# A change to a kernel

A Trainium2 kernel in raw Bass. Each change is traced through the code before it is run; then its result is given, and at the end why.

## The inputs

From the reference program:

~~~python
kernel_name = 'mk_sandwich_d1_jaxref_r4_669de5'
~~~

The reference program's inputs, by name, type and shape:

~~~text
L0_attn_x: float32 [1, 4096, 256]
L0_attn_w_qkv: float32 [256, 768]
L0_attn_b_qkv: float32 [768]
L0_attn_w_proj: float32 [256, 256]
L0_attn_b_proj: float32 [256]
L0_ffn_q_proj_w: float32 [128, 256]
L0_ffn_router_w: float32 [48, 128]
L0_ffn_aux_keys: float32 [1024, 128]
L0_ffn_aux_values: float32 [1024, 256]
L0_ffn_reliability_mask: float32 [1024]
L0_ffn_unc_w1: float32 [64, 256]
L0_ffn_unc_b1: float32 [64]
L0_ffn_unc_w2: float32 [1, 64]
L0_ffn_unc_b2: float32 [1]
L0_ffn_gate_w1: float32 []
L0_ffn_gate_bias: float32 []
~~~

## The kernel

This version passes the check below. Parts that the changes do not touch are left out, as marked.

~~~python
from contextlib import ExitStack
import concourse.bass as bass
from concourse import mybir
F32 = mybir.dt.float32
BF16 = mybir.dt.bfloat16
F32R = mybir.dt.float32r
ALU = mybir.AluOpType
ACT = mybir.ActivationFunctionType
AX = mybir.AxisListType
P = 128
CH = 512
EPS = 1e-5
NB = 2
HALF = 64
# ... lines 15 to 18 left out
def sandwich_kernel(nc, x, w_qkv, b_qkv, w_proj, b_proj, q_proj_w, router_w, aux_keys, aux_values,
                    reliability_mask, unc_w1, unc_b1, unc_w2, unc_b2, gate_w1, gate_bias, out):
    _, T, C = x.shape
    H = 16
    D = C // H
    NT = T // P
    NC = T // CH
    TPC = CH // P
    CC = C // P
    BOT = q_proj_w.shape[0]
    RD = router_w.shape[0]
    N = aux_keys.shape[0]
    NV = N // P
    F1 = unc_w1.shape[0]
    SCALE = float(D) ** -0.5
    RSQ = float(RD) ** -0.5
    ROWS = 3 * D
    MROW = 2 * D
    MROWS = 3
    LOADS = 2 * len(SLOT_ROW)
    KG = NT // 2
# ... lines 40 to 46 stand in the diff
    x_t = x[0].rearrange("(t p) c -> p t c", p=P)
    out_t = out[0].rearrange("(t p) c -> p t c", p=P)
    parts_dram = nc.dram_tensor("qk_parts", (2, 2, C, T), F32, kind="Internal").ap()
    with ExitStack() as ctx:
        def sb(name, shape, dt=F32):
            return ctx.enter_context(nc.sbuf_tensor(name, shape, dt))
        def sem(name):
            return ctx.enter_context(nc.semaphore(name))
        ps = ctx.enter_context(nc.psum_tensor("ps", [P, 8, CH], F32))
# ... lines 56 to 62 stand in the diff
        k_stack = sb("k_stack", [P, NB, T], F32R)
        q_raw = nc.alloc_sbuf_tensor_at("q_raw", [P, NB * T], F32, offset=q_at)
        k_raw = nc.alloc_sbuf_tensor_at("k_raw", [P, NB * T], F32, offset=k_at)
        qk_part = nc.alloc_sbuf_tensor_at("qk_part", [P, 4, 2, CH], F32, offset=q_at)
        v_head = sb("v_head", [P, NB, NT, 32])
        aT = sb("aT", [P, CC, CH])
        o_sb = sb("o_sb", [P, CH])
        ident = sb("ident", [P, P])
        ident_bf = sb("ident_bf", [P, P], BF16)
        sel = sb("sel", [P, 2 * (D + 1)])
        stats = sb("stats", [P, TPC, 6])
# ... lines 74 to 80 stand in the diff
        nm_rest = sb("nm_rest", [P, 2, TPC])
        nm_parts = sb("nm_parts", [P, TPC, MROWS], BF16)
        rinv = sb("rinv", [P, TPC, 2])
        lead = sb("lead", [P, 1])
        v_rows = v_all[:, :].rearrange("p (t c) -> p t c", c=C)
        xn = work[:, 0:1024].rearrange("p (t c) -> p t c", t=TPC)
        wqkv = work[:, 2048:3584].rearrange("p (k n) -> p k n", k=CC)
        qk_f32 = k_raw[:, 0:4 * CH].rearrange("p (g t) -> p g t", g=4)
        bv = work[:, 3584:4096].rearrange("p (a c) -> p a c", a=2)
# ... lines 90 to 96 stand in the diff
        hT = work[:, 4096:5120].rearrange("p (k t) -> p k t", k=CC)
        queryT = work[:, 5120:5632]
        rqT = work[:, 5632:6144]
        g1T = work[:, 6144:6656]
        o2 = [work[:, 1024 * b:1024 * (b + 1)].rearrange("p (t c) -> p t c", t=TPC) for b in range(4)]
        res = [work[:, 1024 * (b + 4):1024 * (b + 5)].rearrange("p (t c) -> p t c", t=TPC) for b in range(2)]
        picked_flat = [q_raw[:, 1024 * (b + 2):1024 * (b + 3)] for b in range(2)]
        wts_flat = [k_raw[:, 1024 * b:1024 * (b + 1)] for b in range(2)]
        picked = [v.rearrange("p (a n) -> p a n", a=2) for v in picked_flat]
        wts = [v.rearrange("p (a n) -> p a n", a=2) for v in wts_flat]
        sc_bank = [4, 6]
        values = k_raw[:, 4096:6144].rearrange("p (v c) -> p v c", v=NV)
        rkT = k_raw[:, 6144:7168]
        wproj = k_raw[:, 7168:7680].rearrange("p (k n) -> p k n", k=CC)
        bproj = k_raw[:, 7680:8192].rearrange("p (a c) -> p a c", a=2)
        keys = q_raw[:, 4096:5120].rearrange("p (v c) -> p v c", v=NV)
        keysT = q_raw[:, 5120:6144]
        qpw = q_raw[:, 6144:6400]
        qpT = q_raw[:, 6400:6656].rearrange("p (k n) -> p k n", k=CC)
        routw = q_raw[:, 6656:6784]
        routT = q_raw[:, 6784:6784 + RD]
        u1w = q_raw[:, 6848:7104]
        u1T = q_raw[:, 7104:7232].rearrange("p (k n) -> p k n", k=CC)
        ones = q_raw[:, 7232:7360]
        small = q_raw[:, 7360:7424]
        u1b, u2w, u2b, gw, gb = (small[:, i:i + 1] for i in range(5))
        lvs, lvm, lvr = (small[:, i:i + 1] for i in range(5, 8))
        nbias, wsum, wrec = (small[:, i:i + TPC] for i in range(8, 8 + 3 * TPC, TPC))
        lv, learned, gate, gtmp = (q_raw[:, i:i + NT] for i in range(7424, 7424 + 4 * NT, NT))
# ... lines 126 to 131 stand in the diff
        def agg_tile(n):
            return attn_h[:, :, bass.ds(n, 1), :].rearrange("p h a d -> p (h a) d")
        x_in = [sem(f"x_in{c}") for c in range(3)]
        wqkv_in = sem("wqkv_in")
        w_in = sem("w_in")
        primed = sem("primed")
        consts = sem("consts")
        st_own = sem("st_own")
        st_done = sem("st_done")
        rstd_own = sem("rstd_own")
        rstd_done = sem("rstd_done")
        pool_own = sem("pool_own")
        xn_ready = sem("xn_ready")
        t_ready = sem("t_ready")
# ... lines 146 to 153 left out
        v_evac = sem("v_evac")
# ... lines 155 to 157 left out
        exp_done = sem("exp_done")
        m_ready = sem("m_ready")
        max_used = sem("max_used")
        negmax_ready = sem("negmax_ready")
        nmparts_ready = sem("nmparts_ready")
        vhead_ready = sem("vhead_ready")
        pv_done = sem("pv_done")
        o_evac = sem("o_evac")
        comb_ready = sem("comb_ready")
        rinv_done = sem("rinv_done")
        comb_used = sem("comb_used")
        mrow_ready = sem("mrow_ready")
        mrow_done = sem("mrow_done")
# ... lines 171 to 184 left out
        y_evac = sem("y_evac")
# ... lines 186 to 204 left out
        wT_psum = sem("wT_psum")
        wT_ready = sem("wT_ready")
        agg_psum = sem("agg_psum")
        agg_ready = sem("agg_ready")
        lv_ready = sem("lv_ready")
        lv_own = sem("lv_own")
        lvt_ready = sem("lvt_ready")
        g_own = sem("g_own")
        g_e = sem("g_e")
        g_a = sem("g_a")
        o_own = sem("o_own")
        o_var = sem("o_var")
        o_rs = sem("o_rs")
        o_pow = sem("o_pow")
# ... lines 219 to 225 stand in the diff
                  wT_psum: 2}
        block = ctx.enter_context(nc.Block())
        @block.sync
        def _(sp):
            for c in range(NC):
                sp.dma_start(x_sb[:, TPC * c:TPC * (c + 1), :], x_t[:, TPC * c:TPC * (c + 1), :]).then_inc(x_in[min(c, 2)], 16)
            with sp.Fori(0, NC) as c:
                for g in range(4):
                    sp.wait_ge(split_done, c * 4 + (g + 1 + CREDIT[split_done]))
                    dst = parts_dram[g // 2, :, (g % 2) * P:(g % 2 + 1) * P, bass.ds(c * CH, CH)]
                    sp.dma_start(dst.rearrange("r f t -> f r t"), qk_part[:, g, :, :]).then_inc(parts_out[g], 16)
            for g in range(4):
                sp.wait_ge(parts_out[g], 16 * (NC + 1))
            def load_stack(h, b):
                for row, pq, pk in zip(SLOT_ROW, SLOT_Q, SLOT_K):
                    for stack, qk, part in ((k_stack, 1, pk), (q_stack, 0, pq)):
                        sp.dma_start(stack[row:row + D, b, 0:T].bitcast(F32), parts_dram[qk, part, bass.ds(h * D, D), :]
# ... lines 243 to 245 left out
            with sp.Fori(1, H // NB) as r:
                for u in range(NB):
                    sp.wait_ge(pv_done, r * (NB * PAIRS * KG) + ((u - 1) * PAIRS * KG + CREDIT[pv_done]))
                    load_stack(r * NB + u, 1 - u)
            sp.wait_ge(pv_done, (ITS - PAIRS) * KG + CREDIT[pv_done])
# ... lines 251 to 268 left out
            with sp.Fori(0, NC // 2) as c2:
                for b in range(2):
                    sp.wait_ge(res_ready, c2 * 2 + (b + 1 + CREDIT[res_ready]))
                    sp.dma_start(out_t[:, bass.ds(c2 * (2 * TPC) + b * TPC, TPC), :], res[b]).then_inc(out_done[b], 16)
# ... lines 273 to 275 left out
        def _(pool):
# ... lines 277 to 286 left out
            pool.tensor_copy(ident_bf[:], ident[:]).then_inc(consts, 1)
# ... lines 288 to 302 left out
            with pool.Fori(0, NC) as c:
                x_powers(c)
            pool.memset(sel[:], 0.0).then_inc(consts, 1)
            pool.memset(o_sb[:], 1.0).then_inc(consts, 1)
            pool.memset(v_head[:], 0.0).then_inc(consts, 1)
            pool.wait_ge(consts, 7)
            pool.memset(v_head[:, :, :, D], 1.0).then_inc(consts, 1)
            pool.wait_ge(consts, 8)
            for j in range(4):
                half = sel[:, (j // 2) * (D + 1):(j // 2 + 1) * (D + 1)]
                pool.affine_select(out=half, in_=half, compare_op=ALU.not_equal, fill=1.0, base=-32 * j,
                                   pattern=[[-1, D + 1]], channel_multiplier=1).then_inc(consts, 1)
                pool.wait_ge(consts, 9 + j)
            pool.wait_ge(split_done, 4 * NC + CREDIT[split_done])
            pool.memset(k_stack[MROW:MROW + D, :, :].bitcast(F32), 1.0).then_inc(rows_set, 1)
            for g in range(4):
                pool.wait_ge(parts_out[g], 16 * (NC + 1))
            pool.memset(q_stack[MROW:MROW + D, :, :].bitcast(F32), 0.0).then_inc(rows_set, 1)
            pool.wait_ge(rows_set, 2)
            def copy_v(h, b):
                pool.tensor_copy(v_head[:, b, :, 0:D], v_rows[:, :, bass.ds(h * D, D)]).then_inc(vhead_ready, 1)
            with pool.Fori(0, NC) as c:
                for j in range(2):
                    pool.wait_ge(v_evac, c * 2 + (j + 1 + CREDIT[v_evac]))
                    pair = v_rows[:, bass.ds(c * TPC + 2 * j, 2), :]
# ... lines 328 to 330 left out
            def split_max(mi):
                pool.wait_ge(negmax_ready, mi + 1 + CREDIT[negmax_ready])
                pool.wait_ge(mrow_ready, mi + CREDIT[mrow_ready])
                pool.sem_inc(pool_passed, 1)
                pool.tensor_copy(nm_parts[:, :, 0], negmax[:, :]).then_inc(pool_own, 1)
                pool.wait_ge(pool_own, mi * 4 + 1)
                pool.tensor_tensor(nm_rest[:, 0, :], negmax[:, :], nm_parts[:, :, 0], ALU.subtract).then_inc(pool_own, 1)
                pool.wait_ge(pool_own, mi * 4 + 2)
                pool.sem_inc(pool_passed, 1)
                pool.tensor_copy(nm_parts[:, :, 1], nm_rest[:, 0, :]).then_inc(pool_own, 1)
                pool.wait_ge(pool_own, mi * 4 + 3)
                pool.tensor_tensor(nm_rest[:, 1, :], nm_rest[:, 0, :], nm_parts[:, :, 1], ALU.subtract).then_inc(pool_own, 1)
                pool.wait_ge(pool_own, mi * 4 + 4)
                pool.sem_inc(pool_passed, 1)
                pool.tensor_copy(nm_parts[:, :, 2], nm_rest[:, 1, :]).then_inc(nmparts_ready, 1)
            with pool.Fori(0, AHEAD) as c:
                split_max(c)
            def next_head(h, b):
                pool.wait_ge(pv_done, h * (PAIRS * KG) + CREDIT[pv_done])
                pool.sem_inc(pool_passed, 1)
                copy_v(h + 1, 1 - b)
                with pool.Fori(0, NC) as c:
                    split_max(h * NC + c + AHEAD)
            with pool.Fori(0, H // NB - 1) as r:
                next_head(r * NB, 1)
                next_head(r * NB + 1, 0)
            next_head(H - 2, 1)
            pool.wait_ge(pv_done, (ITS - PAIRS) * KG + CREDIT[pv_done])
            pool.memset(rkT, 0.0).then_inc(w3_init, 1)
            pool.memset(ones, 1.0).then_inc(w3_init, 1)
            with pool.Fori(H * NC - NC + AHEAD, H * NC) as c:
                split_max(c)
            def stage_attn(c):
                pool.wait_ge(aT_psum, c + CREDIT[aT_psum])
                pool.sem_inc(pool_passed, 1)
                for i in range(TPC):
                    last = pool.tensor_copy(stage_a[:, i, :].rearrange("p (h d) -> p h d", h=H),
                                            attn_h[:, :, bass.ds(c * TPC + i, 1), :].rearrange("p h a d -> p (h a) d"))
# ... lines 369 to 373 left out
            pool.wait_ge(comb_used, ITS - PAIRS + 2 + CREDIT[comb_used])
# ... lines 375 to 377 left out
            pool.wait_ge(comb_used, ITS + 1 + CREDIT[comb_used])
# ... lines 379 to 383 left out
            with pool.Fori(1, NC - 2) as c:
# ... lines 385 to 396 left out
            def add_result(c, b, out_count):
# ... lines 398 to 400 left out
                pool.tensor_tensor(res[b % 2], o2[b], x_sb[:, bass.ds(c * TPC, TPC), :], ALU.add).then_inc(res_ready, 1)
            result_powers(0, 0)
            with pool.Fori(0, NC // 4 - 1) as c4:
# ... lines 404 to 412 left out
        def _(act):
            act.wait_ge(primed, 1)
            act.activation(lead[:, :], ident[:, 0:1], ACT.Copy)
            def move_xnT(c):
                act.wait_ge(t_ready, c + 1)
                act.activation(xnT[:, bass.ds(c, 1), :, :].rearrange("p a k t -> p (a k) t"), ps[:, 0:2, :],
                               ACT.Copy).then_inc(xnT_ready, 1)
# ... lines 420 to 429 left out
            with act.Fori(0, NC - 1) as c:
# ... lines 431 to 436 left out
            def copy_xnT(c, b):
                act.wait_ge(v_ready, c * 2 + (CREDIT[v_ready] - 2))
                act.activation(v_src[b], xnT[:, bass.ds(c, 1), :, :].rearrange("p a k t -> p (a k) t"),
                               ACT.Copy).then_inc(vsrc_ready, 1)
            def evacuate_v(c):
                for j in range(2):
                    act.wait_ge(v_ready, c * 2 + (j + 1 + CREDIT[v_ready]))
                    act.activation(v_rows[:, bass.ds(c * TPC + 2 * j, 2), :],
                                   ps[:, 4 + j, :].rearrange("p (a c) -> p a c", a=2), ACT.Copy).then_inc(v_evac, 1)
            copy_xnT(0, 0)
            with act.Fori(0, NC // 2 - 1) as c2:
                for b in range(2):
                    copy_xnT(c2 * 2 + (b + 1), 1 - b)
                    evacuate_v(c2 * 2 + b)
# ... lines 451 to 490 stand in the diff
                attend(h * PAIRS + (PAIRS - 1), (1 - b, 0))
            with act.Fori(0, H // NB - 1) as r:
                attend_head(r * NB, 1)
                attend_head(r * NB + 1, 0)
# ... lines 495 to 501 stand in the diff
                act.wait_ge(agg_psum, n + CREDIT[agg_psum])
                act.activation(wT2, ps[:, 0:2, :], ACT.Copy).then_inc(wT_ready, 1)
            def exponentials(c, i):
                n = c * TPC + i
                act.wait_ge(picked_ready, n + 1)
                act.wait_ge(wT_psum, n - 1 + CREDIT[wT_psum])
                act.activation(wts[i % 2], ps[:, sc_bank[i % 2]:sc_bank[i % 2] + 2, :], ACT.Exp,
                               bias=nbias[:, i:i + 1], scale=RSQ).then_inc(e_ready, 1)
            def stage_block(c):
                act.wait_ge(h_ready, c + 1)
                act.wait_ge(hT_psum, c + CREDIT[hT_psum])
                act.activation(stage_h, v_rows[:, bass.ds(c * TPC, TPC), :], ACT.Copy).then_inc(stage_h_ready, 1)
            def ffn_chunk(c, two_ahead, one_ahead=True):
                act.wait_ge(hT_psum, c + 1 + CREDIT[hT_psum])
                act.activation(hT, ps[:, 0:2, :], ACT.Copy).then_inc(hT_ready, 1)
                act.wait_ge(qy_psum, c + 1)
                act.activation(queryT, ps[:, 4, :], ACT.Copy).then_inc(qy_ready, 1)
                act.wait_ge(rq_psum, c + 1)
                act.activation(rqT[0:RD, :], ps[0:RD, 6, :], ACT.Copy).then_inc(rq_ready, 1)
# ... lines 521 to 532 left out
            with act.Fori(0, NC - 2) as c:
# ... lines 534 to 536 left out
            act.activation(lv, hvar[:, :], ACT.Ln, bias=1.0).then_inc(lv_ready, 1)
            act.wait_ge(g_own, 3)
            act.activation(gtmp, learned, ACT.Exp, scale=-1.0).then_inc(g_e, 1)
            act.wait_ge(g_a, 1)
            act.activation(gtmp, gate, ACT.Exp, scale=-1.0).then_inc(g_e, 1)
            with act.Fori(0, NC // 4) as c4:
                for b in range(4):
                    act.wait_ge(o_rs, c4 * 4 + (b + 1))
                    for i in range(TPC):
                        last = act.activation(o2[b][:, i, :], o2[b][:, i, :], ACT.Identity,
                                              bias=o_shift[:, b, i:i + 1], scale=o_rstd[:, b, i:i + 1])
                    last.then_inc(z_ready, 1)
        @block.vector
        def _(dve):
# ... lines 551 to 560 left out
            def x_tile(c, i):
                return x_sb[:, bass.ds(c * TPC + i, 1), :].rearrange("p a c -> p (a c)")
# ... lines 563 to 577 left out
            dve.wait_ge(x_in[1], 16)
            x_stats(1)
            def x_chunk(c, stats_ahead):
                dve.wait_ge(t_ready, c + 1)
                norm_chunk(c + 1)
                split(c, 0)
                split(c, 1)
                if stats_ahead:
                    dve.wait_ge(x_in[2], 16 * (NC - 2))
                    x_stats(c + 2)
                split(c, 2)
                split(c, 3)
            with dve.Fori(0, NC - 2) as c:
                x_chunk(c, True)
# ... lines 592 to 599 stand in the diff
                dve.wait_ge(rinv_done, it + 1)
# ... lines 601 to 616 stand in the diff
                        dve.tensor_reduce(negmax[:, :], partial[:, :, :], AX.X, ALU.max,
                                          negate=True).then_inc(negmax_ready, 1)
            def h_tile(c, i):
                return v_rows[:, bass.ds(c * TPC + i, 1), :].rearrange("p a c -> p (a c)")
            def project_out(c):
                for j in range(2):
                    dve.wait_ge(y_psum, c * 2 + (j + 1 + CREDIT[y_psum]))
                    dve.tensor_tensor(v_rows[:, bass.ds(c * TPC + 2 * j, 2), :], ps[:, 2 + j, :].rearrange("p (a c) -> p a c", a=2),
                                      bproj, ALU.add).then_inc(y_evac, 1)
            def projected_stats(c):
                dve.wait_ge(y_evac, c * 2 + (2 + CREDIT[y_evac]))
                tile_stats(lambda i: h_tile(c, i), c * 7, y_own).then_inc(var_ready, 1)
            def add_block(c):
                dve.wait_ge(rs_ready, c * 2 + 1)
# ... lines 631 to 635 left out
                xc = x_sb[:, bass.ds(c * TPC, TPC), :]
                dve.tensor_tensor(xc, xc, v_rows[:, bass.ds(c * TPC, TPC), :], ALU.add).then_inc(y_own, 1)
# ... lines 638 to 646 left out
            def norm_stats(c):
# ... lines 648 to 650 left out
                dve.tensor_copy(hvar[:, bass.ds(c * TPC, TPC)], mv[:, 0:TPC, 1]).then_inc(y_own, 1)
# ... lines 652 to 670 left out
            def keep_agg(c, i):
# ... lines 672 to 674 left out
                dve.tensor_scalar(agg_tile(n), ps[:, 2 + i % 2, 0:C].rearrange("p (h d) -> p h d", h=H),
                                  wrec[:, i:i + 1], None, ALU.mult).then_inc(agg_ready, 1)
            def ffn_chunk(c, ahead):
                take_top(c, 0)
                if ahead:
                    project_out(c + 1)
                weigh(c, 0)
                dve.wait_ge(l_psum, c + 1)
                dve.tensor_copy(learned[:, bass.ds(c * TPC, TPC)], ps[:, 3, 0:TPC]).then_inc(l_ready, 1)
                take_top(c, 1)
                if ahead:
# ... lines 686 to 688 left out
                keep_agg(c, 0)
                if ahead:
                    add_block(c + 1)
                weigh(c, 2)
                take_top(c, 3)
                keep_agg(c, 1)
                if ahead:
                    block_stats(c + 1)
                weigh(c, 3)
                if ahead:
                    norm_block(c + 1)
                keep_agg(c, 2)
                if ahead:
# ... lines 702 to 713 stand in the diff
                (routT, ps[:, 2, 2 * P:2 * P + RD]),
                (u1T, ps[:, 2, 3 * P:4 * P].rearrange("p (k n) -> p k n", k=CC)),
            )):
                if n == 0:
                    dve.wait_ge(w3_t, 1)
                dve.tensor_copy(dst, src).then_inc(w3_e, 1)
            dve.tensor_scalar(rkT[MASKROW:MASKROW + 1, :], rkT[MASKROW:MASKROW + 1, :], float(RD) ** 0.5, None,
# ... lines 721 to 733 stand in the diff
            def step(sem_, n, ins):
                ins.then_inc(sem_, 1)
                dve.wait_ge(sem_, n)
            dve.wait_ge(lv_ready, 1)
            dve.reduce_sum(lvs, lv, axis=AX.X).then_inc(lv_own, 1)
            dve.tensor_scalar(learned, learned, u2b, None, ALU.add).then_inc(g_own, 1)
            dve.wait_ge(lvt_ready, 1)
            dve.tensor_scalar(lvm, ps[:, 2, 0:1], 1.0 / T, 1e-6, ALU.mult, ALU.add).then_inc(g_own, 1)
            dve.wait_ge(g_own, 2)
            dve.reciprocal(lvr, lvm).then_inc(g_own, 1)
            dve.wait_ge(g_own, 3)
            dve.tensor_scalar(lv, lv, lvr, 0.5, ALU.mult, ALU.mult).then_inc(g_own, 1)
            dve.wait_ge(g_e, 1)
# ... lines 747 to 760 left out
            with dve.Fori(0, NC // 4) as c4:
                for b in range(4):
# ... lines 763 to 765 left out
                    for i in range(TPC):
                        n = c * TPC + i
                        last = dve.scalar_tensor_tensor(
                            out=o2[b][:, i, :].rearrange("p (h d) -> p h d", h=H), in0=agg_tile(n),
                            scalar=gate[:, bass.ds(n, 1)], in1=h_tile(c, i).rearrange("p (h d) -> p h d", h=H),
# ... lines 771 to 777 left out
        def _(pe):
# ... lines 779 to 791 left out
            def xnT_block(c, k):
                return xnT[:, bass.ds(c, 1), k, :].rearrange("p a t -> p (a t)")
            def project_v(c, b, j):
                pe.wait_ge(vsrc_ready, c + 1)
                pe.wait_ge(v_evac, c * 2 + (j + 1))
# ... lines 797 to 803 left out
            pe.wait_ge(xn_ready, TPC)
            transpose_chunk(xn, t_ready)
            pe.wait_ge(wqkv_in, 16)
            with pe.Fori(0, NC - 1) as c:
                project_qk(c, 0)
                project_qk(c, 1)
                pe.wait_ge(xn_ready, c * TPC + 2 * TPC)
                transpose_chunk(xn, t_ready)
                project_qk(c, 2)
                project_qk(c, 3)
            for g in range(4):
                project_qk(NC - 1, g)
            with pe.Fori(0, NC // 4) as c2:
# ... lines 817 to 913 stand in the diff
            next_loaded(H - 2, 1, H // NB)
            def transpose_weights():
                pe.wait_ge(w3_in, 16 * W3_LOADS)
                pe.wait_ge(max_used, H * NC * 16 + CREDIT[max_used])
                for v in range(NV):
                    pe.transpose(ps[:, v // 4, P * (v % 4):P * (v % 4 + 1)], keys[:, v, :], ident[:, :])
                for k in range(CC):
                    pe.transpose(ps[:, 2, P * k:P * (k + 1)], qpw[:, P * k:P * (k + 1)], ident[:, :])
                    pe.transpose(ps[:, 2, 3 * P + F1 * k:3 * P + F1 * (k + 1)], u1w[0:F1, P * k:P * (k + 1)],
                                 ident[0:F1, 0:F1])
                pe.transpose(ps[:, 2, 2 * P:2 * P + RD], routw[0:RD, :], ident[0:RD, 0:RD]).then_inc(w3_t, 1)
            def route_keys():
                pe.wait_ge(w3_e, 4)
                for a in range(2):
                    last = pe.matmul(ps[0:RD, a, :], routT, keysT[:, CH * a:CH * (a + 1)], start=True, stop=True)
                last.then_inc(w3_t, 1)
            def attn_transpose(c):
                pe.wait_ge(stage_a_ready, c + 1)
                transpose_chunk(stage_a, aT_psum)
            def project_out(c, j):
                pe.wait_ge(aT_ready, c + 1)
                pe.wait_ge(y_evac, c * 2 + (j + 1))
                for a in range(2):
                    i = 2 * j + a
                    for k in range(CC):
                        last = pe.matmul(ps[:, 2 + j, C * a:C * (a + 1)], aT[:, k, P * i:P * (i + 1)], wproj[:, k, :],
                                         start=(k == 0), stop=(k == CC - 1))
                last.then_inc(y_psum, 1)
# ... lines 942 to 953 stand in the diff
                for a in range(2):
                    last = pe.matmul(ps[:, sc_bank[i % 2] + a, :], rqT[0:MASKROW + 1, P * i:P * (i + 1)],
                                     rkT[0:MASKROW + 1, CH * a:CH * (a + 1)], start=True, stop=True)
                last.then_inc(sc_psum, 1)
            def ffn_chunk(c, one_ahead, two_ahead):
                pe.wait_ge(wT_ready, c * TPC + CREDIT[wT_ready])
                pe.wait_ge(stage_h_ready, c + 1)
                transpose_chunk(stage_h, hT_psum)
                pe.wait_ge(agg_ready, c * TPC + CREDIT[agg_ready])
                if one_ahead:
                    project_out(c + 1, 0)
                pe.wait_ge(hT_ready, c + 1)
                pe.wait_ge(e_ready, c * TPC + CREDIT[e_ready])
# ... lines 967 to 976 left out
                if one_ahead:
                    project_out(c + 1, 1)
# ... lines 979 to 985 left out
                if two_ahead:
                    attn_transpose(c + 2)
# ... lines 988 to 1009 left out
            with pe.Fori(0, NC - 2) as c:
# ... lines 1011 to 1014 left out
            pe.wait_ge(agg_ready, NT + CREDIT[agg_ready])
# ... lines 1016 to 1019 left out
def kernel(**inputs):
# ... lines 1021 to 1025 left out
    for name in INPUTS:
        a = np.ascontiguousarray(inputs[name])
        arrays[name] = a
        args.append(nc.dram_tensor(name, a.shape, mybir.dt.from_np(a.dtype), kind="ExternalInput").ap())
    shape = arrays["L0_attn_x"].shape
    args.append(nc.dram_tensor("out", shape, F32, kind="ExternalOutput").ap())
# ... lines 1032 to 1034 left out
~~~

## The check

Each version is built for the chip and then run in the instruction-level simulator with its race detector on. The run must end, and the outputs must be finite and agree with the reference within bounds. A version can fail by a data race, a semaphore race, a deadlock, NaN or inf, wrong values, a read of memory that it has not written, or a refusal by the build. The simulator fills memory that was never written with NaN and refuses most reads of bytes that still belong to an earlier tile.

## Change 1, to the kernel above

~~~diff
--- before.py
+++ after.py
@@ -40,7 +40,25 @@
     AHEAD = 2
     PAIRS = NC // 2
     ITS = H * PAIRS
-    LEAD = 6
+    LEAD = 8
+    DEPTH = 4
+    LAG = 2
+    PVH = CH // 2
+    SRING = 3
+    S_BANK = [4, 5, 6]
+    O_BANK = 7
+    ROW_UNITS = (7, 14)
+    COMB_UNIT = 4
+    COMB_AFTER = LEAD + 2 * COMB_UNIT + 1
+    ring = []
+    for g in range(KG):
+        ring += [("score", 4 * g + i) for i in range(4)]
+        if g in ROW_UNITS:
+            ring.append(("row", ROW_UNITS.index(g)))
+    RING = len(ring)
+    score_at = [ring.index(("score", n)) for n in range(4 * KG)]
+    row_at = [ring.index(("row", n)) for n in range(2)]
+    assert RING % SRING == 0 and LEAD % 2 == 0
     W3_LOADS = 14
     MASKROW = 64
     assert D == 16 and H % NB == 0 and C == 256 and T == 4096 and BOT == P and RD <= MASKROW and N == 1024
@@ -56,7 +74,7 @@
         x_sb = sb("x_sb", [P, NT, C])
         v_all = sb("v_all", [P, NT * C])
         attn = sb("attn", [P, NC * TPC * C + 8 * D])
-        work = sb("work", [P, 6656])
+        work = sb("work", [P, DEPTH * 4 * CH])
         q_at = nc.sbuf_base
         q_stack = sb("q_stack", [P, NB, T], F32R)
         k_at = nc.sbuf_base
@@ -74,7 +92,6 @@
         mv = sb("mv", [P, TPC, 2])
         rstd = sb("rstd", [P, TPC])
         veps = sb("veps", [P, TPC])
-        hvar = sb("hvar", [P, NT])
         minus_half = sb("minus_half", [P, TPC])
         partial = sb("partial", [P, TPC, 4])
         negmax = sb("negmax", [P, TPC])
@@ -90,7 +107,7 @@
         bqk = work[:, 4096:4100]
         xnT = attn[:, 0:NC * CC * CH].rearrange("p (c k t) -> p c k t", c=NC, k=CC)
         v_src = [work[:, 1024 * b:1024 * (b + 1)].rearrange("p (k t) -> p k t", k=CC) for b in range(2)]
-        probs = work[:, 0:2 * 4 * CH].rearrange("p (r j t) -> p r j t", r=2, j=4)
+        probs = work[:, 0:DEPTH * 4 * CH].rearrange("p (r j t) -> p r j t", r=DEPTH, j=4)
         v_head_flat = v_head[:, :, :, :].rearrange("p b t d -> p (b t d)")
         stage_a = v_head_flat[:, 1024:2048].rearrange("p (t c) -> p t c", t=TPC)
         stage_h = work[:, 3072:4096].rearrange("p (t c) -> p t c", t=TPC)
@@ -126,6 +143,7 @@
         top8 = q_raw[:, 7552:7584].rearrange("p (i e) -> p i e", i=TPC)
         o_mv = q_raw[:, 7584:7616].rearrange("p (b t s) -> p b t s", b=4, s=2)
         o_rstd, o_nmean, o_shift = (q_raw[:, i:i + 16].rearrange("p (b t) -> p b t", b=4) for i in range(7616, 7664, 16))
+        hvar = q_raw[:, 7664:7664 + NT]
         wT = q_raw[:, 0:1024].rearrange("p (v t) -> p v t", v=NV)
         wT2 = q_raw[:, 0:1024].rearrange("p (a n) -> p a n", a=2)
         attn_h = attn[:, 8 * D:].rearrange("p (h t d) -> p h t d", h=H, t=NT)
@@ -219,7 +237,7 @@
         z_ready = sem("z_ready")
         res_ready = sem("res_ready")
         out_done = [sem("out_done0"), sem("out_done1")]
-        CREDIT = {exp_done: 2, max_used: 2, pv_done: 4, o_evac: 1, comb_used: 1, nmparts_ready: 1, negmax_ready: 1,
+        CREDIT = {exp_done: SRING, max_used: 2, pv_done: 4, o_evac: 1, comb_used: 1, nmparts_ready: 1, negmax_ready: 1,
                   res_ready: 4, mrow_ready: 1, mrow_done: 1, y_psum: 1,
                   f_ready: 8, split_done: 4, v_evac: 2, v_ready: 4, aT_psum: 1, hT_psum: 1, y_evac: 2, e_ready: 2, wT_ready: 1,
                   agg_ready: 2, l_ready: 1, agg_psum: 1,
@@ -451,40 +469,43 @@
             copy_xnT(NC - 1, 1)
             evacuate_v(NC - 2)
             evacuate_v(NC - 1)
-            def move_max_row(b, c, n):
+            def move_max_row(b, c, n, m):
                 act.wait_ge(mrow_ready, n + 1 + CREDIT[mrow_ready])
-                act.activation(q_stack[MROW:MROW + MROWS, b, bass.ds(c * CH, CH)], ps[0:MROWS, 7, :],
+                bank = S_BANK[(row_at[m] if n is not m else m - 2) % SRING]
+                act.activation(q_stack[MROW:MROW + MROWS, b, bass.ds(c * CH, CH)], ps[0:MROWS, bank, :],
                                ACT.Copy).then_inc(mrow_done, 1)
             def exponential(g, i, it):
                 if i == 0:
-                    act.wait_ge(pv_done, it * KG + (g - 1 + CREDIT[pv_done]))
+                    act.wait_ge(pv_done, it * KG + (g + 1 - DEPTH + CREDIT[pv_done]))
                 act.wait_ge(s_ready, it * (4 * KG) + (4 * g + i + 1))
-                act.activation(probs[:, g % 2, i, :], ps[:, 4 + i % 2, :], ACT.Exp, scale=SCALE).then_inc(exp_done, 1)
+                bank = S_BANK[score_at[4 * g + i] % SRING]
+                act.activation(probs[:, g % DEPTH, i, :], ps[:, bank, :], ACT.Exp, scale=SCALE).then_inc(exp_done, 1)
             def move_aT(c):
                 act.wait_ge(aT_psum, c + 1 + CREDIT[aT_psum])
                 act.wait_ge(y_psum, c * 2 + CREDIT[y_psum])
                 act.activation(aT[:, :, :], ps[:, 0:2, :], ACT.Copy).then_inc(aT_ready, 1)
             def attend(it, next_row, move_after={}):
-                for g in range(KG):
+                for g in range(LAG, KG):
                     for i in range(4):
-                        if g in (8, KG - 1) and i == 2 and next_row:
-                            odd = g // (KG - 1)
-                            move_max_row(next_row[0], next_row[1] + odd, it * 2 + (2 + odd))
-                        if g or i >= 2:
-                            exponential(g, i, it)
+                        exponential(g, i, it)
+                    if g in ROW_UNITS and next_row:
+                        m = ROW_UNITS.index(g)
+                        move_max_row(next_row[0], next_row[1] + m, it * 2 + (2 + m), m)
                     if g in move_after:
                         move_aT(move_after[g])
                 if next_row:
-                    exponential(0, 0, it + 1)
-                    exponential(0, 1, it + 1)
+                    for g in range(LAG):
+                        for i in range(4):
+                            exponential(g, i, it + 1)
                 act.wait_ge(pv_done, it * KG + (KG + CREDIT[pv_done]))
                 act.wait_ge(comb_ready, it + 1)
-                act.activation(o_sb[:, :], ps[:, 6, :], ACT.Copy).then_inc(o_evac, 1)
+                act.activation(o_sb[:, :], ps[:, O_BANK, :], ACT.Copy).then_inc(o_evac, 1)
             act.wait_ge(rows_set, 2)
-            move_max_row(1, 0, 0)
-            move_max_row(1, 1, 1)
-            exponential(0, 0, 0)
-            exponential(0, 1, 0)
+            move_max_row(1, 0, 0, 0)
+            move_max_row(1, 1, 1, 1)
+            for g in range(LAG):
+                for i in range(4):
+                    exponential(g, i, 0)
             def attend_head(h, b):
                 with act.Fori(0, PAIRS - 1) as j:
                     attend(h * PAIRS + j, (b, j * 2 + 2))
@@ -495,7 +516,7 @@
             attend_head(H - 2, 1)
             with act.Fori(0, PAIRS - 1) as j:
                 attend(j + (H - 1) * PAIRS, (0, j * 2 + 2))
-            attend(ITS - 1, None, {5: 0, 12: 1})
+            attend(ITS - 1, None, {8: 0, KG - 1: 1})
             def move_wT(c, i):
                 n = c * TPC + i
                 act.wait_ge(wT_psum, n + 1 + CREDIT[wT_psum])
@@ -592,8 +613,8 @@
             x_chunk(NC - 2, False)
             for g in range(4):
                 split(NC - 1, g)
-            def combine_used(it):
-                o = ps[:, 7, 0:64 * TPC].rearrange("p (i e) -> p i e", i=TPC)[:, :, 0:2 * (D + 1)].rearrange(
+            def combine_used(it, bank):
+                o = ps[:, bank, 0:64 * TPC].rearrange("p (i e) -> p i e", i=TPC)[:, :, 0:2 * (D + 1)].rearrange(
                     "p i (a d) -> p i a d", a=2)
                 dve.wait_ge(comb_ready, it + 1)
                 dve.reciprocal(rinv[:, :, :], o[:, :, :, D]).then_inc(rinv_done, 1)
@@ -601,16 +622,17 @@
                 dve.tensor_tensor(attn[:, bass.ds(it * (8 * D), 8 * D)].rearrange("p (a i d) -> p i a d", a=2, i=TPC),
                                   o[:, :, :, 0:D], rinv[:, :, :].unsqueeze(3).to_broadcast([P, TPC, 2, D]),
                                   ALU.mult).then_inc(comb_used, 1)
-            def row_max(first, pieces, it):
+            def row_max(first, pieces, it, turn):
                 for p in pieces:
                     k, mi = p % 16, first + p // 16
+                    slot = (p + turn + (it is not None and p > COMB_AFTER)) % 2
                     if k == 0:
                         dve.wait_ge(negmax_ready, mi + CREDIT[negmax_ready])
                     dve.wait_ge(m_ready, mi * 16 + (k + 1))
-                    dve.tensor_reduce(partial[:, k // 4, k % 4:k % 4 + 1], ps[:, 2 * (k % 2):2 * (k % 2) + 2, :], AX.XY,
+                    dve.tensor_reduce(partial[:, k // 4, k % 4:k % 4 + 1], ps[:, 2 * slot:2 * slot + 2, :], AX.XY,
                                       ALU.max).then_inc(max_used, 1)
-                    if p == LEAD + 3 and it is not None:
-                        combine_used(it)
+                    if p == COMB_AFTER and it is not None:
+                        combine_used(it, 2 * turn)
                     if k == 15:
                         dve.wait_ge(max_used, mi * 16 + (16 + CREDIT[max_used]))
                         dve.wait_ge(nmparts_ready, mi + CREDIT[nmparts_ready])
@@ -702,12 +724,12 @@
                     norm_stats(c + 1)
                 keep_agg(c, 3)
             with dve.Fori(0, AHEAD) as c:
-                row_max(c, range(16), None)
-            row_max(AHEAD, range(LEAD), None)
-            with dve.Fori(0, ITS - 2) as it:
-                row_max(it * 2 + AHEAD, range(LEAD, LEAD + 32), it)
-            row_max((ITS - 2) * 2 + AHEAD, range(LEAD, 32), ITS - 2)
-            combine_used(ITS - 1)
+                row_max(c, range(16), None, 0)
+            row_max(AHEAD, range(LEAD), None, 0)
+            with dve.Fori(0, ITS // 2 - 1) as it2:
+                for turn in range(2):
+                    row_max(it2 * 4 + (2 * turn + AHEAD), range(LEAD, LEAD + 32), it2 * 2 + turn, turn)
+            row_max((ITS - 2) * 2 + AHEAD, range(LEAD, 32), ITS - 2, 0)
             for n, (dst, src) in enumerate((
                 (keysT.rearrange("p (a n) -> p a n", a=2), ps[:, 0:2, :]),
                 (qpT, ps[:, 2, 0:2 * P].rearrange("p (k n) -> p k n", k=CC)),
@@ -721,13 +743,14 @@
                               ALU.mult).then_inc(w3_e, 1)
             dve.wait_ge(w3_t, 2)
             dve.tensor_copy(rkT[0:RD, :].rearrange("p (a n) -> p a n", a=2), ps[0:RD, 0:2, :]).then_inc(w3_e, 1)
+            combine_used(ITS - 1, 3)
             project_out(0)
             projected_stats(0)
             add_block(0)
             block_stats(0)
             norm_block(0)
             norm_stats(0)
-            combine_used(ITS)
+            combine_used(ITS, S_BANK[2])
             with dve.Fori(0, NC - 1) as c:
                 ffn_chunk(c, True)
             ffn_chunk(NC - 1, False)
@@ -817,97 +840,133 @@
                 for b in range(2):
                     for j in range(2):
                         project_v(c2 * 2 + b, b, j)
-            def max_pair(k, mi, b1, c):
-                pe.wait_ge(max_used, mi * 16 + (k + 1))
-                for e in range(2):
-                    last = pe.matmul(ps[:, 2 * (k % 2) + e, :],
-                                     q_stack[HALF:HALF + ROWS, b1, c * CH + (k // 4) * P:c * CH + (k // 4 + 1) * P],
-                                     k_stack[HALF:HALF + ROWS, b1, CH * (2 * (k % 4) + e):CH * (2 * (k % 4) + e + 1)],
-                                     start=True, stop=True)
-                last.then_inc(m_ready, 1)
-            def score(g, i, it, b, j):
-                pe.wait_ge(exp_done, it * (4 * KG) + (4 * g + i + 1))
+            def max_half(k, e, mi, b1, c, slot, since_comb=2):
+                if e == 0:
+                    pe.wait_ge(max_used, mi * 16 + (k + 1 + (since_comb == 0)))
+                last = pe.matmul(ps[:, 2 * slot + e, :],
+                                 q_stack[HALF:HALF + ROWS, b1, c * CH + (k // 4) * P:c * CH + (k // 4 + 1) * P],
+                                 k_stack[HALF:HALF + ROWS, b1, CH * (2 * (k % 4) + e):CH * (2 * (k % 4) + e + 1)],
+                                 start=True, stop=True)
+                if e == 1:
+                    last.then_inc(m_ready, 1)
+            def bank_free(it, at, rows=True):
+                what, n = ring[at - SRING]
+                if what == "row" and not rows:
+                    what, n = ring[at - 2 * SRING]
+                if what == "score":
+                    pe.wait_ge(exp_done, it * (4 * KG) + (n + 1 - (4 * KG if at < SRING else 0) + CREDIT[exp_done]))
+                else:
+                    pe.wait_ge(mrow_done, it * 2 + (AHEAD + n + 1 + CREDIT[mrow_done]))
+                return S_BANK[at % SRING]
+            def score(g, i, it, b, j, rows):
+                if g == 0 and i % 2 == 0:
+                    pe.wait_ge(mrow_done, it * 2 + (i // 2 + 1 + CREDIT[mrow_done]))
+                bank = bank_free(it, score_at[4 * g + i], rows)
                 tile = 2 * g + i % 2
                 at = j * (2 * CH) + (i // 2) * CH
-                pe.matmul(ps[:, 4 + i % 2, :], k_stack[0:HALF, b, P * tile:P * (tile + 1)],
+                pe.matmul(ps[:, bank, :], k_stack[0:HALF, b, P * tile:P * (tile + 1)],
                           q_stack[0:HALF, b, at:at + CH], start=True, stop=True).then_inc(s_ready, 1)
-            def weighted_values(g, it, b):
-                pe.wait_ge(exp_done, it * (4 * KG) + (4 * g + 4 + CREDIT[exp_done]))
-                if g == 0:
-                    pe.wait_ge(o_evac, it + 1)
+            def weighted_values(g, half, it, b):
+                if half == 0:
+                    pe.wait_ge(exp_done, it * (4 * KG) + (4 * g + 4 + CREDIT[exp_done]))
+                    if g == 0:
+                        pe.wait_ge(o_evac, it + 1)
+                cols = slice(PVH * half, PVH * (half + 1))
                 for i in range(4):
-                    last = pe.matmul(ps[32 * i:32 * i + 32, 6, :], v_head[:, b, 2 * g + i % 2, :], probs[:, g % 2, i, :],
-                                     start=(g == 0), stop=(g == KG - 1))
-                last.then_inc(pv_done, 1)
-            def combine(it):
+                    last = pe.matmul(ps[32 * i:32 * i + 32, O_BANK, cols], v_head[:, b, 2 * g + i % 2, :],
+                                     probs[:, g % DEPTH, i, cols], start=(g == 0 and half == 0), stop=(g == KG - 1 and half == 1))
+                if half == 1:
+                    last.then_inc(pv_done, 1)
+            def combine(it, bank):
                 pe.wait_ge(o_evac, it + 1)
                 pe.wait_ge(comb_used, it + 1)
                 for i in range(TPC):
-                    last = pe.matmul(ps[:, 7, 64 * i:64 * i + 2 * (D + 1)], o_sb[:, P * i:P * (i + 1)], sel[:, :],
+                    last = pe.matmul(ps[:, bank, 64 * i:64 * i + 2 * (D + 1)], o_sb[:, P * i:P * (i + 1)], sel[:, :],
                                      start=True, stop=True)
                 last.then_inc(comb_ready, 1)
-            def max_row(n, combined):
+            def max_row(n, bank):
                 pe.wait_ge(nmparts_ready, n + 1 + CREDIT[nmparts_ready])
-                pe.wait_ge(mrow_done, n + CREDIT[mrow_done])
-                pe.wait_ge(comb_used, combined + CREDIT[comb_used])
                 for i in range(TPC):
-                    last = pe.matmul(ps[0:MROWS, 7, P * i:P * (i + 1)], nm_parts[:, i, :], ident_bf[:, :],
+                    last = pe.matmul(ps[0:MROWS, bank, P * i:P * (i + 1)], nm_parts[:, i, :], ident_bf[:, :],
                                      start=True, stop=True)
                 last.then_inc(mrow_ready, 1)
-            def first_scores(it, b, j):
-                pe.wait_ge(mrow_done, it * 2 + (1 + CREDIT[mrow_done]))
-                score(0, 0, it, b, j)
-                score(0, 1, it, b, j)
+            def unit(g, it, b, j, ahead, before):
+                turn = j % 2
+                def max_ahead(e4):
+                    p = LEAD + 2 * g + e4 // 2
+                    if p // 16 < len(ahead):
+                        since_comb = p - COMB_AFTER - 1
+                        if since_comb == 1 and e4 % 2 == 0:
+                            pe.wait_ge(comb_used, it + 1 + CREDIT[comb_used])
+                        max_half(p % 16, e4 % 2, it * 2 + (AHEAD + p // 16), *ahead[p // 16],
+                                 (p + turn + (since_comb >= 0)) % 2, since_comb)
+                score(g, 0, it, b, j, bool(ahead))
+                max_ahead(0)
+                score(g, 1, it, b, j, bool(ahead))
+                max_ahead(1)
+                if before and g != LAG:
+                    weighted_values(before[0], 0, *before[1:])
+                score(g, 2, it, b, j, bool(ahead))
+                max_ahead(2)
+                max_ahead(3)
+                score(g, 3, it, b, j, bool(ahead))
+                if before:
+                    if g == LAG:
+                        weighted_values(before[0], 0, *before[1:])
+                    weighted_values(before[0], 1, *before[1:])
             def attend(it, b, j, ahead, following, extra={}):
-                def max_ahead(p):
-                    if p // 16 < len(ahead):
-                        max_pair(p % 16, it * 2 + (AHEAD + p // 16), *ahead[p // 16])
-                for g in range(KG):
-                    if g:
-                        score(g, 0, it, b, j)
-                        max_ahead(LEAD + 2 * g)
-                        score(g, 1, it, b, j)
-                        weighted_values(g - 1, it, b)
-                    else:
-                        pe.wait_ge(mrow_done, it * 2 + (2 + CREDIT[mrow_done]))
-                        max_ahead(LEAD + 2 * g)
-                    score(g, 2, it, b, j)
-                    max_ahead(LEAD + 2 * g + 1)
-                    score(g, 3, it, b, j)
-                    if g == 1:
-                        combine(it)
-                    if g in (7, KG - 2) and following:
-                        max_row(it * 2 + (AHEAD + g // (KG - 2)), it + 1)
+                for g in range(LAG, KG):
+                    unit(g, it, b, j, ahead, (g - LAG, it, b))
+                    if g == COMB_UNIT:
+                        if ahead:
+                            pe.wait_ge(max_used, it * 32 + (AHEAD * 16 + COMB_AFTER + CREDIT[max_used]))
+                        combine(it, 2 * (j % 2) if ahead else 3)
+                    if g in ROW_UNITS and following:
+                        m = ROW_UNITS.index(g)
+                        max_row(it * 2 + (AHEAD + m), bank_free(it, row_at[m]))
                     if g in extra:
                         extra[g]()
-                if following:
-                    first_scores(it + 1, *following)
-                weighted_values(KG - 1, it, b)
-            def attend_head(h, b):
+                for g in range(LAG):
+                    if following:
+                        unit(g, it + 1, *following, (KG - LAG + g, it, b))
+                    else:
+                        for half in range(2):
+                            weighted_values(KG - LAG + g, half, it, b)
+            def chunks_ahead(b, j, last=False):
+                chunks = [(b, c) for c in range(2 * j + 2, min(2 * j + 5, NC))]
+                if not last:
+                    chunks += [(1 - b, c) for c in range(3 - len(chunks))]
+                return chunks
+            def attend_head(h, b, last=False):
                 first = h * PAIRS
                 pe.wait_ge(vhead_ready, h + 1)
                 pe.sem_inc(pe_passed, 1)
                 for j in range(PAIRS - 2):
-                    attend(first + j, b, j, [(b, j * 2 + c) for c in (2, 3, 4)], (b, j + 1))
+                    attend(first + j, b, j, chunks_ahead(b, j), (b, j + 1, chunks_ahead(b, j + 1, last)))
                 return first
             def next_loaded(h, b, n):
                 first = attend_head(h, b)
                 pe.wait_ge(stack_in[1 - b], n * (16 * LOADS))
-                attend(first + (PAIRS - 2), b, PAIRS - 2, [(b, NC - 2), (b, NC - 1), (1 - b, 0)], (b, PAIRS - 1))
-                attend(first + (PAIRS - 1), b, PAIRS - 1, [(1 - b, 0), (1 - b, 1), (1 - b, 2)], (1 - b, 0))
+                attend(first + (PAIRS - 2), b, PAIRS - 2, chunks_ahead(b, PAIRS - 2),
+                       (b, PAIRS - 1, chunks_ahead(b, PAIRS - 1)))
+                attend(first + (PAIRS - 1), b, PAIRS - 1, chunks_ahead(b, PAIRS - 1), (1 - b, 0, chunks_ahead(1 - b, 0)))
             pe.wait_ge(stack_in[1], 16 * LOADS)
             for c in range(AHEAD):
                 for k in range(16):
-                    max_pair(k, c, 1, c)
+                    for e in range(2):
+                        max_half(k, e, c, 1, c, k % 2)
                     if k % 4 == 1:
                         project_v(c * 2 + (NC // 2 + k // 8), k // 8, k // 4 % 2)
-            max_row(0, 0)
+            pe.wait_ge(v_evac, 2 * NC + CREDIT[v_evac])
+            max_row(0, S_BANK[-2 % SRING])
             for k in range(LEAD):
-                max_pair(k, AHEAD, 1, AHEAD)
-            max_row(1, 0)
+                for e in range(2):
+                    max_half(k, e, AHEAD, 1, AHEAD, k % 2)
+            max_row(1, S_BANK[-1 % SRING])
             pe.wait_ge(vhead_ready, 1)
             pe.wait_ge(rows_set, 2)
-            first_scores(0, 1, 0)
+            for g in range(LAG):
+                unit(g, 0, 1, 0, chunks_ahead(1, 0), None)
             with pe.Fori(0, H // NB - 1) as r:
                 next_loaded(r * NB, 1, r + 1)
                 next_loaded(r * NB + 1, 0, r + 2)
@@ -942,12 +1001,15 @@
             def first_transpose():
                 pe.wait_ge(w3_e, 6)
                 attn_transpose(0)
-            attend_head(H - 1, 0)
-            attend(ITS - 2, 0, PAIRS - 2, [(0, NC - 2), (0, NC - 1)], (0, PAIRS - 1))
+            def second_projection():
+                pe.wait_ge(comb_used, ITS + CREDIT[comb_used])
+                project_out(0, 1)
+            attend_head(H - 1, 0, True)
+            attend(ITS - 2, 0, PAIRS - 2, chunks_ahead(0, PAIRS - 2, True), (0, PAIRS - 1, []))
             attend(ITS - 1, 0, PAIRS - 1, [], None,
-                   {1: transpose_weights, 3: route_keys, 5: first_transpose, 7: lambda: project_out(0, 0),
-                    8: lambda: project_out(0, 1), 12: lambda: attn_transpose(1)})
-            combine(ITS)
+                   {2: transpose_weights, 4: route_keys, 6: first_transpose, 10: lambda: project_out(0, 0),
+                    11: second_projection, 13: lambda: attn_transpose(1)})
+            combine(ITS, S_BANK[2])
             def lookup_scores(c, i):
                 n = c * TPC + i
                 pe.wait_ge(e_ready, n - 1 + CREDIT[e_ready])
~~~

### Trace

1. Hunks in order.
   - Constants: `LEAD` 8, `DEPTH` 4, `LAG` 2, score banks 4, 5, 6, `O_BANK` 7, and a Python `ring`.
   - `work` grows to 8192 columns; `hvar` moves to `q_raw[:, 7664:7696]`; `probs` gets four slots.
   - `CREDIT[exp_done]` becomes 3.
   - ACT: row moves, exponentials two units ahead, `o_sb` from bank 7.
   - DVE: `row_max` slot parity, `combine_used` bank argument, changed tail order.
   - PE: `max_half`, `bank_free`, `unit`, halved `weighted_values`, and combines in banks 0, 2, 3 and 6.

2. Space, in bytes per partition. `x_sb`, `v_all`, `work`, `q_stack` and `k_stack` take 5·32768 = 163840. `attn` adds 33280, `v_head` 8192, `aT` 4096, `o_sb` 2048, `ident` 512 and `ident_bf` 256, for 212224. `sel` and `stats` padded to 32 bytes add 256, and ten small tiles add 352: 212832. The Trainium skill's SBUF page gives about 208 KiB usable (212992). It fits.

3. Ring arithmetic. KG=16 gives 64 scores + 2 rows = 66, and 66 % 3 = 0. Row 0 is at 32, row 1 at 61. Unit 7's scores end at 31 and unit 14's at 60, matching PE order. The ACT bank is `S_BANK[position % 3]`, the same. The first rows have `n is m`, giving -2 % 3 = 1 (bank 5) and bank 6, as in PE's `max_row` calls. Later n is symbolic or large, so `row_at[m]` applies.

4. Are the score banks freed? At it=0, positions 0 to 2 wait for `exp_done` 1, 2, 3, all primed by the credit. Bank 5 still held row 0, but `mrow_done >= 2` precedes score 0. Bank 6 held row 1, but `mrow_done >= 3` precedes score 2. Bank 4 held V, and `pe.wait_ge(v_evac, 2 * NC + CREDIT[v_evac])` closes that. Position 3 waits for 4, the first real exponential. Position 35 follows row 0 and waits for `mrow_done` it·2+4, which is row it·2+2 moved. In the last iteration there are no rows, and `ring[at - 6]` is score 29, in the same bank.

5. Probability slots. Exponential unit G needs PV unit G-4 finished, a real count of G-3. The wait is G+1 with credit 4, which is exact. PE issues PV g-2 after unit g's scores, so ACT is not starved. First trip: slots 0 and 1 overwrite `v_src` and `wqkv`, but the exponentials wait for scores issued after every `project_v`. The tensor page states that matmuls complete in program order.

6. PV halves. Only g=0, half 0 has `start`. Per the Trainium skill's PSUM page, `first_mm` clears bits over the whole bank in the written quadrant. Half 1 then overwrites clear bits and later units add to both halves. Each i owns one quadrant, so the sums are right. Starting half 1 with `start` would have cleared half 0's bits, and the code does not do that.

7. Max slots. PE and DVE both flip parity at p=18 (`COMB_AFTER` = 17). Turn 0: p=16 slot 0, p=17 slot 1, combine bank 0, p=18 slot 1, p=19 slot 0. p=18 adds one to its `max_used` wait, so p=17 is consumed. p=19 waits for `comb_used` it+2, which is combine it used. Combine waits for it·32+51 = 49 real + 2, which is p=16 consumed. p=39 of turn 0 takes slot 0, and p=8 of turn 1 slot 1. DVE's `turn` equals j % 2 because PAIRS is 4.

8. Do the rows arrive? Unit 3 ends p=15 and unit 11 ends p=31, so both maxima precede rows at units 7 and 14. DVE's combine at p=17 waits for PE's combine after unit 4, issued before p=18. No cycle appears. ACT's `o_sb` copy waits for PV 15, which PE issues in unit 1 of the next iteration; PE first needs that copy at unit 2's PV. Unit 2's score 3 needs the exponential of its score 0, which follows the copy, and the copy needs only earlier PE work.

9. Head change. `chunks_ahead` yields (2,3,4), (4,5,6), (6,7,next 0), (next 0,1,2). The next stack is first read at p≥32 of pair 2, after the `stack_in` wait. Units 0 and 1 use only the first chunk. `vhead_ready` is waited for before unit 2's PV.

10. Last iteration. Transposes at unit 2 wait for all `max_used`. `combine(63, 3)` at unit 4 precedes `route_keys`, and DVE reads bank 3 after its weight copies, so no cycle. `second_projection` waits for `comb_used` 65, which frees bank 3. `move_aT(0)` at ACT unit 8 needs PE unit 6; PE unit 10 waits for it. `move_aT(1)` at unit 15 needs transposes from unit 13 and both projections, already issued.

11. `hvar` lies in the b=1 half of `q_raw`, past `o_shift` (ends 7664). Head 15 uses b=0, and DVE has waited for weights transposed after head 14 ended. `norm_stats` writes it and ACT reads it by the same name before `lv_ready`. No overlap with a printed view.

12. The remaining place is `combine(ITS, S_BANK[2])`. Its write to bank 6 waits for `o_evac`, which ACT raises after all exponentials, so that side closes. Is `combine_used(ITS, S_BANK[2])`'s read ordered before the next write, the route query later read by `ps[0:RD, 6, :]`? The printed `lookup_scores` and `ffn_chunk` lines carry no `comb_used` wait. Pool waits for `comb_used` ITS + 1 plus its credit before later work, and PE may inherit it through a semaphore that Pool raises after that wait. The query matmul and the lines around it are left out, so this can be neither closed nor made into a failure. Bank 7, the old home, also had a later lookup user relying on unseen order.

13. Forecast: bank credits, slot parity, PV bits and the unit schedule agree on every printed line. The riskiest new access whose order is printed is p=18/p=19 around the combine, closed by `(since_comb == 0)` and the `comb_used` wait. The final bank 6 read stays the main doubt, and a PSUM race there would be the first failure if nothing hidden orders it. A pass is somewhat the more likely.

Verdict before the run: it passes the check (chance of passing: 60 in 100).

### Result

The version passed the check. It also gave the right result on a Trainium2 chip.

## Why change 1 passed

A near version failed with a data race:

~~~text
PsumBankConflict: PSUM bank conflict (core 0): PE WRITE(ps) and the earlier DVE READ(ps) both use PSUM bank 3, partitions 0-31, and nothing orders them: the earlier instruction is DVE instruction #2438 and engine PE is only synchronized with DVE instructions through #2436.
Prior Instruction I-4313 : DVE TensorTensor wait:S[rinv_done]>=64 out=[dt.float32@attn_set+8064:[[8320, 128], [1, 128]]] in=[dt.float32@ps_set+1536:[[4096, 128], [64, 4], [17, 2], [1, 16]], dt.float32@rinv_set:[[8, 128], [1, 8], [0, 16]]] op=AluOpType.mult  update:S[comb_used]++1
[cut]
~~~

From that version to this one:

~~~diff
--- before.py
+++ after.py
@@ -620,5 +620,5 @@
                 dve.reciprocal(rinv[:, :, :], o[:, :, :, D]).then_inc(rinv_done, 1)
                 dve.wait_ge(rinv_done, it + 1)
-                dve.tensor_tensor(attn[:, bass.ds(it * (8 * D), 8 * D)].rearrange("p (a i d) -> p a i d", a=2, i=TPC),
+                dve.tensor_tensor(attn[:, bass.ds(it * (8 * D), 8 * D)].rearrange("p (a i d) -> p i a d", a=2, i=TPC),
                                   o[:, :, :, 0:D], rinv[:, :, :].unsqueeze(3).to_broadcast([P, TPC, 2, D]),
                                   ALU.mult).then_inc(comb_used, 1)
@@ -1002,9 +1002,12 @@
                 pe.wait_ge(w3_e, 6)
                 attn_transpose(0)
+            def second_projection():
+                pe.wait_ge(comb_used, ITS + CREDIT[comb_used])
+                project_out(0, 1)
             attend_head(H - 1, 0, True)
             attend(ITS - 2, 0, PAIRS - 2, chunks_ahead(0, PAIRS - 2, True), (0, PAIRS - 1, []))
             attend(ITS - 1, 0, PAIRS - 1, [], None,
                    {2: transpose_weights, 4: route_keys, 6: first_transpose, 10: lambda: project_out(0, 0),
-                    11: lambda: project_out(0, 1), 13: lambda: attn_transpose(1)})
+                    11: second_projection, 13: lambda: attn_transpose(1)})
             combine(ITS, S_BANK[2])
             def lookup_scores(c, i):
~~~

The easiest break was PSUM bank 3 in the last iteration. PE writes the combine there with `combine(it, 2 * (j % 2) if ahead else 3)`, DVE reads it in `combine_used(ITS - 1, 3)`, and PE then reuses bank 3 as `ps[:, 2 + j, ...]` in `project_out(0, 1)`.

The guards inside `project_out` do not order that read. `y_evac` at 2 is met by its credit of 2, and `aT_ready` comes from ACT. PE's last earlier DVE wait that is not met by credit, `w3_e` 6, covers the final `rkT` copy, which precedes the combine read.

`pe.wait_ge(comb_used, ITS + CREDIT[comb_used])` supplies the order. It asks for 65, which is 64 real uses plus one credit, and the 64th is raised by the read of iteration 63.

The near version called `project_out(0, 1)` directly. It also differed in the output view of `combine_used`, which changes where the values land in `attn` and not the order of PE and DVE. Its message names a DVE TensorTensor with `S[rinv_done]>=64`, reading `ps` at offset 1536, which is bank 3, with PE synchronized only through #2436. The PE instruction is not named; it is likely the first matmul of `project_out(0, 1)`.

The deciding rule comes from the message: a PE write and a DVE read in one bank need an order. The PSUM page agrees, by bank and quadrant.

The trace in hindsight. The forecast was right. Step 10 decided it: "`second_projection` waits for `comb_used` 65, which frees bank 3". Step 13 nevertheless ranked p=18/p=19 as the riskiest access whose order is printed.

Step 5 is false in "PE issues PV g-2 after unit g's scores". For every g except `LAG`, half 0 of the PV is issued after score 1 and before scores 2 and 3. Its conclusion still holds, because that PV waits only for unit g-2's exponentials.

The other numbers recount correctly, including 212832 bytes, row positions 32 and 61 and the `max_used` waits.

Step 12 rested on left-out lines. The pass settles its doubt about the last bank 6 read in the simulator; the chip run gave the right result.

To carry over. When a combine's output moves to a PSUM bank that another matmul soon reuses, check that PE waits for the reader's own semaphore, with its credit counted, or inherits that wait through another engine, and not only for the reusing matmul's evacuation credits.
